# Causal multi-head attention with output projection and a quantised linear layer

A Trainium2 kernel in raw Bass, and a series of changes to it. Each change is traced through the code, then its result is given.

The kernel loops over four batches and, within each, over eight pairs of heads; the tensor, scalar, vector and Pool engines each call `pair_steps` and get the same list of steps for a pair. An `st` step puts transposed scores in one of three `ST` banks, and the scalar and vector engines turn them into the two f16 halves of a unit of `P`. A `pv` step multiplies units of `P` by `V` into one of two `PV` banks; the scalar engine copies part of the bank to `pv_lo`, the vector engine forms `pv_num` and `pv_rec`, and Pool multiplies them into `ost`. Projections and row maxima for the next pair run between these steps through three `WK` banks. Counting semaphores order the engines against one another, and several of them, `pv_full`, `pv_free` and `o_done` among them, are given a start of 2.

## The inputs

The reference program's inputs, by name, type and shape:

~~~text
L0_attn_x: float32 [4, 1024, 1024]
L0_attn_W_qkv: float32 [3072, 1024]
L0_attn_b_qkv: float32 [3072]
L0_attn_W_out: float32 [1024, 1024]
L0_attn_b_out: float32 [1024]
L0_ffn_input2: float32 [1024, 1024]
L0_ffn_scale: float32 []
L0_ffn_scale1: float32 []
~~~

## The kernel

This version passes the check below. Parts that the changes do not touch are left out, as marked.

~~~python
import concourse.bass as bass
from concourse import mybir
from contextlib import ExitStack
B, S, H = 4, 1024, 1024
HEADS, D = 16, 64
PAIRS = HEADS // 2
T = 128
NT = S // T
CH = 512
VW = 2 * D + 2
ST_UNITS = [
    [(0, 0, 512)],
    [(1, 128, 384), (3, 384, 128)],
    [(2, 256, 256), (6, 768, 256)],
    [(0, 512, 512)], [(1, 512, 512)], [(2, 512, 512)], [(3, 512, 512)],
    [(4, 512, 512)],
    [(5, 640, 384), (7, 896, 128)],
]
MAX_UNITS = [
    [(0, 0, 128), (2, 0, 384)],
    [(1, 0, 256), (5, 512, 256)],
    [(3, 0, 512)],
    [(4, 0, 512)],
    [(4, 512, 128), (6, 512, 384)],
    [(5, 0, 512)],
# ... lines 26 to 29 left out
NU = len(ST_UNITS)
SEGS = 4
def block_at(kb, qt):
    for u, parts in enumerate(ST_UNITS):
        off = 0
        for k, q0, w in parts:
            if k == kb and q0 <= qt * T < q0 + w:
                return u, off + qt * T - q0
            off += w
    raise ValueError((kb, qt))
def pair_steps(with_next, first_pair=False):
    proj = [("proj", n, s) for n in range(4) for s in range(SEGS)] if with_next else []
    maxi = []
    if with_next:
        for h in range(2):
            maxi += [("max", h, u) for u in range(NU)] + [("mt", h, 0)]
    out = [("st", 0, 0), ("st", 0, 1)]
    att = [("st", 0, 2), ("st", 0, 3), ("st", 0, 4), ("pv", 0, 0), ("st", 0, 5), ("pv", 0, 1)]
    att += [("st", 0, 6), ("st", 0, 7), ("st", 0, 8), ("st", 1, 0), ("st", 1, 1), ("pv", 0, 2), ("pv", 0, 3)]
    att += [("st", 1, 2), ("st", 1, 3), ("st", 1, 4), ("pv", 1, 0), ("st", 1, 5), ("pv", 1, 1)]
    att += [("st", 1, 6), ("st", 1, 7), ("st", 1, 8)]
    tail = [("pv", 1, 2), ("pv", 1, 3)]
    while att or proj:
        if proj:
            out.append(proj.pop(0))
        if att:
            out.append(att.pop(0))
    k = 0
    for m in maxi:
        out.append(m)
        k += 1
        if tail and k in (2, 4, 6, 8):
            out.append(tail.pop(0))
    return out + tail + [("ot", 0, 0), ("ot", 1, 0), ("ot", 2, 0)]
OT_TILES = [(0, 3), (3, 3), (6, 2)]
W_PRO = 1 + 2 * 32
U_X, U_F, U_V = 3 * NT, 2 * NT, 2 * NT
U_NEXT = 4 + 2 * (NU + 1)
U_PAIR = U_NEXT + 3
AT_F = U_X
AT_V = AT_F + U_F
AT_P0 = AT_V + U_V
AT_PAIRS = AT_P0 + U_NEXT
AT_OUT = AT_PAIRS + (PAIRS - 1) * U_PAIR + 3
W_BATCH = AT_OUT + 2 * NT
assert U_PAIR % 3 == 0 and W_BATCH % 3 == 0
SHIFT = 32768.0
NEG = -1.0e30
def block_kernel(nc, x, w_qkv, b_qkv, w_out, b_out, w2, scale, scale1, out):
    fp32, f16, bf16 = mybir.dt.float32, mybir.dt.float16, mybir.dt.bfloat16
    u32 = mybir.dt.uint32
    ALU = mybir.AluOpType
    ACT = mybir.ActivationFunctionType
    AX = mybir.AxisListType
    wqk_d = nc.dram_tensor("wqk_split", (PAIRS, T, 4 * NT * T), f16, kind="Internal").ap()
    wv_d = nc.dram_tensor("wv_split", (NT, T, 2 * NT * T), f16, kind="Internal").ap()
    w2_d = nc.dram_tensor("w2_quantised", (NT, T, H), bf16, kind="Internal").ap()
    y_d = nc.dram_tensor("ffn_part", (B * NT, T, H), fp32, kind="Internal").ap()
# ... lines 88 to 90 left out
    with ctx:
        def sem(name):
            return ctx.enter_context(nc.semaphore(name))
        def small(name, shape, dt):
            return ctx.enter_context(nc.sbuf_tensor(name, shape, dt))
# ... lines 96 to 116 left out
        V = v_r[:, :].bitcast(f16).rearrange("p (t h w) -> p t h w", t=NT, h=HEADS)
        wqk = w_r[:, :].bitcast(f16).rearrange("p (s q l k f) -> p s q l k f", s=2, q=2, l=2, k=NT)
        w2q = w_r[:, :].bitcast(bf16).rearrange("p (k n) -> p k n", k=NT)
        P = p_r[:, :].bitcast(f16).rearrange("p (u l q) -> p u l q", u=NU, l=2)
        xq = p_r[:, 0:4096].bitcast(bf16).rearrange("p (k t) -> p k t", k=NT)
        OT = o_r[:, :].bitcast(f16).rearrange("p (l g t) -> p l g t", l=2, g=PAIRS)
        WV = o_r[:, :].bitcast(f16).rearrange("p (g l k f) -> p g l k f", g=NT, l=2, k=NT)
        WO = wo_r[:, :].bitcast(f16).rearrange("p (l k n) -> p l k n", l=2, k=NT)
        stk = s_r[:, :].bitcast(f16).rearrange("p (r w t) -> p r w t", r=2, w=8)
        QA = [[stk[:, r, 2 * h, :] for h in range(2)] for r in range(2)]
        QB = [[stk[:, r, 2 * h + 1, :] for h in range(2)] for r in range(2)]
        KA = [[stk[:, r, 4 + h, :] for h in range(2)] for r in range(2)]
        KB = [[stk[:, r, 6 + h, :] for h in range(2)] for r in range(2)]
# ... lines 130 to 143 left out
        def s_(name, n=1):
            if name not in col:
                col[name] = (sum(w for _, w in col.values()), n)
            a, w = col[name]
            return sc[:, a:a + w]
        WK = [ctx.enter_context(nc.psum_tensor(f"work{i}", [T, CH], fp32)) for i in range(3)]
        ST = [ctx.enter_context(nc.psum_tensor(f"scores{i}", [T, CH], fp32)) for i in range(3)]
        PV = [ctx.enter_context(nc.psum_tensor(f"pv{i}", [T, CH], fp32)) for i in range(2)]
        work_full = sem("work_full")
        work_hi = sem("work_hi")
        work_free = sem("work_free")
        st_full = sem("st_full")
        st_exp = sem("st_exp")
        st_free = sem("st_free")
        pv_full = sem("pv_full")
        pv_half = sem("pv_half")
        pv_free = sem("pv_free")
        o_done = sem("o_done")
        m_ready = sem("m_ready")
        stage_dma = [sem(f"stage_dma{i}") for i in range(2)]
        m_dma = [sem(f"m_dma{i}") for i in range(2)]
# ... lines 165 to 188 left out
        class Chain:
            def __init__(self, eng, s):
                self.eng, self.s, self.base, self.n = eng, s, 0, 0
            def step(self, ins):
                ins.then_inc(self.s, 1)
                self.n += 1
                self.eng.wait_ge(self.s, self.base + self.n)
        def until(eng, s, value):
            eng.wait_ge(s, value)
            eng.sem_inc(held, 1)
        block = ctx.enter_context(nc.Block())
        @block.sync
        def _(sp):
# ... lines 202 to 204 left out
            for g in range(4):
                src = w_qkv[g * 1024:(g + 1) * 1024, :] if g < 3 else w_out
                for i in range(NT):
                    sp.dma_start(raw[8 * g + i], src[i * T:(i + 1) * T, :]).then_inc(raw_dma[g], 16)
            with sp.Fori(0, NT) as t:
                until(sp, w2_st, t * 16)
# ... lines 211 to 225 left out
            def stacks(n, r, k):
                s, c = n % 2, slice((n % 2) * CH, (n % 2) * CH + CH)
                until(sp, work_free, k)
                for h in range(2):
                    hi, lo = stage[D * h:D * h + D, s, 0, :], stage[D * h:D * h + D, s, 1, :]
                    if n < 2:
                        todo = [(QA[r][h][0:D, c], hi), (QA[r][h][D:T, c], hi), (QB[r][h][0:D, c], lo)]
                    else:
                        todo = [(KA[r][h][0:D, c], hi), (KA[r][h][D:T, c], lo), (KB[r][h][0:D, c], hi)]
                    for dst, src in todo:
                        sp.dma_start(dst, src).then_inc(stage_dma[s], 16)
            def max_rows(h, r, k):
                until(sp, work_free, k)
                for part in range(2):
                    sp.dma_start(QB[r][h][D + part:D + part + 1, :], m_hl[:, h, part, :]).then_inc(m_dma[h], 16)
            with sp.Fori(0, B) as b:
                base = b * W_BATCH + W_PRO
# ... lines 243 to 251 left out
                    sp.dma_start(xt[t % 2], x_t[b * NT + t, :, :]).then_inc(x_dma[t % 2], 16)
                until(sp, work_free, base + 3 + U_X)
                sp.dma_start(bout, b_out.rearrange("(a n) -> a n", a=1).to_broadcast((T, H)))\
                  .then_inc(bout_dma, 16)
                for t in range(NT):
                    if t >= 2:
                        until(sp, work_free, base + 3 + AT_F + 2 * (t - 1))
                    sp.dma_start(xt[t % 2], x_t[b * NT + t, :, :]).then_inc(xf_dma[t % 2], 16)
                    if t >= 1:
                        for half in range(2):
                            until(sp, work_free, base + 3 + AT_F + 2 * (t - 1) + half + 1)
                            sp.dma_start(y_d[b * NT + t - 1, :, half * CH:(half + 1) * CH], yst[half])\
                              .then_inc(y_st[half], 16)
                for half in range(2):
                    until(sp, work_free, base + 3 + AT_F + 2 * (NT - 1) + half + 1)
                    sp.dma_start(y_d[b * NT + NT - 1, :, half * CH:(half + 1) * CH], yst[half])\
                      .then_inc(y_st[half], 16)
                until(sp, work_full, base + AT_V)
                for s in range(2):
                    sp.dma_start(w_r[:, 2048 * s:2048 * s + 2048].bitcast(f16), wqk_d[s, :, :])\
                      .then_inc(w_dma[s], 16)
                for half in range(2):
                    until(sp, y_st[half], (b + 1) * NT * 16)
                for n in range(4):
                    stacks(n, 0, base + 3 + AT_P0 + n + 1)
                for h in range(2):
                    max_rows(h, 0, base + 3 + AT_P0 + 4 + (h + 1) * (NU + 1))
                def pair(p, r, with_next, load):
                    at = base + 3 + AT_PAIRS + p * U_PAIR
                    if load:
                        sp.dma_start(w_r[:, 2048 * r:2048 * r + 2048].bitcast(f16), wqk_d[p + 2, :, :])\
                          .then_inc(w_dma[r], 16)
                    if with_next:
                        until(sp, st_full, (b * PAIRS + p) * 2 * NU)
                        for n in range(4):
                            stacks(n, 1 - r, at + n + 1)
                        for h in range(2):
                            max_rows(h, 1 - r, at + 4 + (h + 1) * (NU + 1))
                with sp.Fori(0, PAIRS // 2 - 1) as j:
                    for r in range(2):
                        pair(2 * j + r, r, True, True)
                pair(PAIRS - 2, 0, True, False)
                until(sp, st_full, (b * PAIRS + PAIRS - 1) * 2 * NU)
                for t in range(NT):
                    if t >= 2:
                        until(sp, out_st[t % 2], b * 64 + 16 * (t // 2))
                    sp.dma_start(xt[t % 2], y_d[b * NT + t, :, :]).then_inc(y_dma[t % 2], 16)
                    if t >= 1:
                        until(sp, work_free, base + 3 + AT_OUT + 2 * t)
                        sp.dma_start(out_t[b * NT + t - 1, :, :], xt[(t - 1) % 2]).then_inc(out_st[(t - 1) % 2], 16)
                until(sp, work_free, base + 3 + AT_OUT + 2 * NT)
                sp.dma_start(out_t[b * NT + NT - 1, :, :], xt[1]).then_inc(out_st[1], 16)
            for s in range(2):
                until(sp, out_st[s], B * 64)
        @block.tensor
        def _(pe):
            def transposes(n, free, srcs, idt, out_of):
                pe.wait_ge(work_free, free)
                for i, s in enumerate(srcs):
                    ins = pe.transpose(out_of(i), s, idt)
                ins.then_inc(work_full, 1)
            pe.wait_ge(consts, 5)
            pe.wait_ge(misc_dma, 48)
            pe.wait_ge(work_free, 1)
            pe.transpose(WK[0][:, 0:24], ost[0:24, 0, :], ident[0:24, 0:24]).then_inc(work_full, 1)
            order = list(range(24, 32))
            for p in range(PAIRS):
                order += [p, 8 + p, 16 + p]
            for i, t in enumerate(order):
                pe.wait_ge(raw_dma[t // 8], 16 * NT)
                for g in range(2):
# ... lines 323 to 325 left out
                    for k in range(4):
                        ins = pe.transpose(bank[:, k * T:(k + 1) * T],
                                           raw[t][:, (4 * g + k) * T:(4 * g + k + 1) * T], ident[:, :])
                    ins.then_inc(work_full, 1)
            with pe.Fori(0, B) as b:
                base = b * W_BATCH + W_PRO
                for t in range(NT):
                    pe.wait_ge(xn_ready, b * NT + t + 1)
                    for g in range(2):
                        n = W_PRO + 3 * t + g
                        pe.wait_ge(work_free, base + 3 * t + g + 1)
                        for k in range(4):
                            ins = pe.transpose(WK[n % 3][:, k * T:(k + 1) * T],
                                               xt[t % 2][:, (4 * g + k) * T:(4 * g + k + 1) * T], ident[:, :])
                        ins.then_inc(work_full, 1)
                    n = W_PRO + 3 * t + 2
                    pe.wait_ge(work_free, base + 3 * t + 3)
                    pe.wait_ge(q_done, NT + b * NT + t + 1)
                    tb = WK[n % 3][:, :].bitcast(bf16)
                    for k in range(NT):
                        ins = pe.transpose(tb[:, k * T:(k + 1) * T], xqt[:, k * T:(k + 1) * T], identb[:, :])
                    ins.then_inc(work_full, 1)
                pe.wait_ge(w2q_dma, (b + 1) * 16)
                pe.wait_ge(work_free, base + 3 + U_X)
                for t in range(NT):
                    for half in range(2):
# ... lines 352 to 354 left out
                        for k in range(NT):
                            ins = pe.matmul(bank[:, :], xq[:, k, t * T:(t + 1) * T],
                                            w2q[:, k, half * CH:(half + 1) * CH],
                                            start=(k == 0), stop=(k == NT - 1))
                        ins.then_inc(work_full, 1)
                pe.wait_ge(wv_dma, (b + 1) * 16)
                for t in range(NT):
# ... lines 362 to 371 left out
                def proj(n, seg, s, k0, free):
                    bank = WK[(W_PRO + k0) % 3]
                    kind, c = n // 2, n % 2
                    if seg == 0:
                        pe.wait_ge(work_free, free + 1)
                    for k in range(seg * NT // SEGS, (seg + 1) * NT // SEGS):
                        for i, (lw, lx) in enumerate(((0, 0), (0, 1), (1, 0))):
                            ins = pe.matmul(bank[:, :], wqk[:, s, kind, lw, k, :],
                                            xs[:, lx, k, c * CH:(c + 1) * CH],
                                            start=(k == 0 and i == 0), stop=(k == NT - 1 and i == 2))
                    if seg == SEGS - 1:
                        ins.then_inc(work_full, 1)
                def maxima(h, u, r, k0, free):
                    bank = WK[(W_PRO + k0) % 3]
                    pe.wait_ge(work_free, free + 1)
                    off = 0
                    for qt, k, w in MAX_UNITS[u]:
# ... lines 389 to 395 left out
                        off += w
                    ins.then_inc(work_full, 1)
                def max_transpose(h, k0, free, ready):
                    bank = WK[(W_PRO + k0) % 3]
                    pe.wait_ge(work_free, free + 1)
                    pe.wait_ge(m_ready, ready)
                    pe.transpose(bank[0:NT, 0:T], m_neg[:, h, :], ident[:, :]).then_inc(work_full, 1)
                at = base + AT_P0
                pe.wait_ge(w_dma[0], b * (PAIRS // 2) * 16 + 16)
# ... lines 405 to 415 left out
                def pair(p, r, with_next, turn):
                    at = base + AT_PAIRS + p * U_PAIR
                    gp = b * PAIRS + p
                    k0 = 0
                    waited = False
                    for kind, a, c in pair_steps(with_next):
                        if kind == "st":
                            if c == 0:
                                pe.wait_ge(m_dma[a], 32 + (gp + 1) * 32)
                            n = a * NU + c
                            bank = ST[n % 3]
                            pe.wait_ge(st_free, gp * 2 * NU + n + 1)
                            off = 0
                            for kb, q0, w in ST_UNITS[c]:
                                pe.matmul(bank[:, off:off + w], KA[r][a][:, kb * T:(kb + 1) * T],
                                          QA[r][a][:, q0:q0 + w], start=True, stop=False)
                                ins = pe.matmul(bank[:, off:off + w], KB[r][a][0:D + 2, kb * T:(kb + 1) * T],
                                                QB[r][a][0:D + 2, q0:q0 + w], start=False, stop=True)
                                if kb * T >= q0:
                                    ins = pe.matmul(bank[:, off:off + T], maskb[:, :], identb[:, :],
                                                    start=False, stop=True, skip_group_check=True)
                                off += w
                            ins.then_inc(st_full, 1)
                        elif kind == "pv":
                            n = a * 4 + c
                            head = 2 * p + a
                            bank = PV[n % 2]
                            pe.wait_ge(st_free, 3 + (gp * 2 + a) * NU + (3 if c < 2 else NU))
                            pe.wait_ge(pv_free, gp * 8 + n + 1)
                            for i in range(2):
                                qt = 2 * c + i
                                o = i * (2 * D + 1)
                                for kb in range(qt + 1):
                                    u, q = block_at(kb, qt)
# ... lines 450 to 452 left out
                                    ins = pe.matmul(bank[:, o:o + D + 1], P[:, u, 1, q:q + T],
                                                    V[:, kb, head, 0:D + 1], start=False, stop=(kb == qt),
                                                    skip_group_check=True)
                            ins.then_inc(pv_full, 1)
                        elif kind == "proj":
                            if a == 0 and c == 0:
# ... lines 459 to 462 left out
                        elif kind == "max":
                            if not waited:
                                for s in range(2):
                                    pe.wait_ge(stage_dma[s], 96 + (gp + 2) * 192)
                                waited = True
                            maxima(a, c, 1 - r, AT_PAIRS + k0, at + k0)
                            k0 += 1
# ... lines 470 to 472 left out
                        elif kind == "ot":
                            if a == 0:
                                pe.wait_ge(o_done, 2 + (gp + 1) * 8)
                            t0, m = OT_TILES[a]
                            bank = WK[(W_PRO + AT_PAIRS + k0) % 3]
                            pe.wait_ge(work_free, at + k0 + 1)
                            for i in range(m):
                                ins = pe.transpose(bank[:, i * T:(i + 1) * T], ost[:, t0 + i, :], ident[:, :])
                            ins.then_inc(work_full, 1)
                            k0 += 1
                with pe.Fori(0, PAIRS // 2 - 1) as j:
# ... lines 484 to 487 left out
                for t in range(NT):
                    for half in range(2):
                        k0 = AT_OUT + 2 * t + half
                        bank = WK[(W_PRO + k0) % 3]
                        if t == 0 and half == 0:
                            pe.wait_ge(work_free, base + 3 + AT_OUT)
                        pe.wait_ge(work_free, base + k0 + 1)
                        for k in range(PAIRS):
                            for i, (lo, lw) in enumerate(((0, 0), (0, 1), (1, 0))):
                                ins = pe.matmul(bank[:, :], OT[:, lo, k, t * T:(t + 1) * T],
                                                WO[:, lw, k, half * CH:(half + 1) * CH],
                                                start=(k == 0 and i == 0), stop=(k == PAIRS - 1 and i == 2))
                        ins.then_inc(work_full, 1)
        @block.scalar
        def _(act):
            act.wait_ge(sc_ready, 1)
            order = [(3, i) for i in range(8)]
            for p in range(PAIRS):
                order += [(0, p), (1, p), (2, p)]
            for i, (m, p) in enumerate(order):
                for g in range(2):
# ... lines 509 to 511 left out
                    if m == 3:
                        if i == 0 and g == 0:
                            act.wait_ge(w2_st, 16 * NT)
                        dst = WO[:, 0, 4 * g:4 * g + 4, p * T:(p + 1) * T]
                    elif m == 2:
                        if p >= 4:
                            act.wait_ge(wv_st[p % 4], 16 * (p // 4))
                        dst = wv_stage[:, p % 4, 0, 4 * g:4 * g + 4, :]
                    else:
                        if p >= 2:
                            act.wait_ge(wqk_st[p % 2], 16 * (p // 2))
                        dst = wqk[:, p % 2, m, 0, 4 * g:4 * g + 4, :]
                    act.activation(dst, src, ACT.Copy, scale=s_("w_s", 4)[:, m:m + 1]).then_inc(work_hi, 1)
            with act.Fori(0, B) as b:
                base = b * W_BATCH + W_PRO
                for t in range(NT):
                    for g in range(2):
                        n = W_PRO + 3 * t + g
                        act.wait_ge(work_full, base + 3 * t + g + 1)
                        act.activation(xs[:, 0, 4 * g:4 * g + 4, t * T:(t + 1) * T],
                                       WK[n % 3][:, :].rearrange("p (k f) -> p k f", k=4), ACT.Copy)\
                           .then_inc(work_hi, 1)
                for t in range(NT):
                    for half in range(2):
                        k0 = AT_V + 2 * t + half
                        act.wait_ge(work_full, base + k0 + 1)
                        act.activation(V[:, t, 8 * half:8 * half + 8, 0:D],
                                       WK[(W_PRO + k0) % 3][:, :].rearrange("p (h d) -> p h d", d=D),
                                       ACT.Copy, scale=s_("c_v")).then_inc(work_hi, 1)
                def proj(n, full, k0, gp, pair_col):
                    bank, s, kind = WK[(W_PRO + k0) % 3], n % 2, n // 2
                    act.wait_ge(work_full, full)
                    until(act, stage_dma[s], 96 + gp * 192 + (n // 2) * 96)
                    c = s_("c_q") if kind == 0 else s_("c_k")
                    bs = bias[:, kind, pair_col]
                    act.activation(stage[:, s, 0, :], bank[:, :], ACT.Identity, bias=bs, scale=c)
                    act.activation(bank[:, :], bank[:, :], ACT.Identity, bias=bs, scale=c).then_inc(work_hi, 1)
                def max_rows(h, full, k0, gp):
                    act.wait_ge(work_full, full)
                    act.wait_ge(m_dma[h], 32 + gp * 32)
                    act.activation(m_hl[:, h, 0, :], WK[(W_PRO + k0) % 3][0:NT, 0:T], ACT.Copy,
                                   scale=1.0 / SHIFT).then_inc(work_hi, 1)
# ... lines 554 to 559 left out
                def pair(p, r, with_next):
                    at = base + AT_PAIRS + p * U_PAIR
                    gp = b * PAIRS + p
                    k0 = 0
                    for kind, a, c in pair_steps(with_next):
                        if kind == "st":
                            n = a * NU + c
                            bank = ST[n % 3]
                            act.wait_ge(st_full, gp * 2 * NU + n + 1)
                            if c == 0:
                                act.wait_ge(pv_full, (gp * 2 + a) * 4)
                            if c == 2:
                                act.wait_ge(pv_full, 2 + (gp * 2 + a) * 4)
                            act.activation(P[:, c, 0, :], bank[:, :], ACT.Exp, scale=s_("e_s"))
                            act.activation(bank[:, :], bank[:, :], ACT.Exp, scale=s_("e_s")).then_inc(st_exp, 1)
                        elif kind == "pv":
                            n = a * 4 + c
                            act.wait_ge(pv_full, 2 + gp * 8 + n + 1)
                            act.wait_ge(pv_free, gp * 8 + n + 1)
                            src = PV[n % 2][:, 0:2 * (2 * D + 1)].rearrange("p (i w) -> p i w", i=2)
                            act.activation(pv_lo[:, n % 2, :, :], src[:, :, D + 1:2 * D + 1], ACT.Copy)\
                               .then_inc(pv_half, 1)
                        elif kind == "proj":
                            if c == SEGS - 1:
                                nxt = p + 1
                                proj(a, at + k0 + 1, AT_PAIRS + k0, gp + 1, slice(nxt, nxt + 1)
                                     if isinstance(nxt, int) else bass.ds(nxt, 1))
                                k0 += 1
                        elif kind == "max":
                            k0 += 1
                        elif kind == "mt":
                            max_rows(a, at + k0 + 1, AT_PAIRS + k0, gp + 1)
                            k0 += 1
                        elif kind == "ot":
                            t0, m = OT_TILES[a]
                            until(act, work_full, at + k0 + 1)
                            cp = slice(p, p + 1) if isinstance(p, int) else bass.ds(p, 1)
                            act.activation(OT[:, 0, p, t0 * T:(t0 + m) * T],
                                           WK[(W_PRO + AT_PAIRS + k0) % 3][:, 0:m * T], ACT.Identity,
                                           bias=bias[:, 2, cp]).then_inc(work_hi, 1)
                            k0 += 1
# ... lines 601 to 605 left out
        HI_PRO = 64
        HI_X, HI_V, HI_NEXT = 2 * NT, 2 * NT, 6
        HI_PAIR = HI_NEXT + 3
        HI_BATCH = HI_X + HI_V + HI_NEXT + (PAIRS - 1) * HI_PAIR + 3
        @block.vector
        def _(v):
            me = Chain(v, dve)
            def quantise_dve(k, src, scale_ap, y, m, q):
                me.step(v.tensor_scalar(y, src, scale_ap, None, ALU.mult))
                me.step(v.tensor_scalar(m.bitcast(u32), y.bitcast(u32), 0x7F800000, None, ALU.bitwise_and))
                v.tensor_scalar(m, m, 2.0 ** -6, 1.5 * 2.0 ** 20, ALU.max, ALU.mult).then_inc(q_m, 1)
                v.wait_ge(q_q, k)
                v.tensor_scalar(y, q, 2.0 ** 119 * 1.125, 0.0, ALU.mult, ALU.mult).then_inc(q_z, 1)
            v.memset(m_part[:, :, :, :], NEG)
            v.sem_inc(work_free, 3)
            v.sem_inc(st_free, 3)
            v.sem_inc(pv_full, 2)
            v.sem_inc(pv_free, 2)
            v.sem_inc(stage_dma[0], 96)
            v.sem_inc(stage_dma[1], 96)
            v.sem_inc(m_dma[0], 32)
            v.sem_inc(m_dma[1], 32)
            rmx = s_("rmx", 8)
            mx = s_("mx", 7)
            for g in range(4):
# ... lines 631 to 635 left out
                me.step(v.tensor_reduce(mx[:, g:g + 1], rmx, AX.X, ALU.max))
            v.wait_ge(work_full, 1)
            me.step(v.tensor_copy(bias[:, :, :].rearrange("p a n -> p (a n)"), WK[0][:, 0:24]))
            v.tensor_reduce(mx[:, 4:6], bias[:, 0:2, :], AX.X, ALU.max, apply_absolute_value=True)\
             .then_inc(work_free, 1)
            v.tensor_reduce(mx[:, 6:7], bias[:, 2, :], AX.X, ALU.max, apply_absolute_value=True)\
             .then_inc(mx_ready, 1)
            v.wait_ge(gmax, 1)
            g = s_("g", 7)
            bd, eb, ew, e1, e2 = s_("bd", 3), s_("eb", 3), s_("ew", 4), s_("e1", 1), s_("e2", 1)
            me.step(v.tensor_scalar(g, g, 2.0 ** -100, 2.0 ** 100, ALU.max, ALU.min))
            me.step(v.tensor_scalar(g[:, 0:2], g[:, 0:2], 2.0 ** -20, None, ALU.max))
            me.step(v.scalar_tensor_tensor(out=bd, in0=g[:, 0:3], scalar=1024.0, in1=g[:, 4:7],
                                           op0=ALU.mult, op1=ALU.add))
            me.step(v.tensor_scalar(eb.bitcast(u32), bd.bitcast(u32), 0x7F800000, None, ALU.bitwise_and))
            me.step(v.tensor_scalar(ew.bitcast(u32), g[:, 0:4].bitcast(u32), 0x7F800000, None, ALU.bitwise_and))
            def power(dst, src, e):
                return v.tensor_scalar(dst.bitcast(u32), src.bitcast(u32), -1.0, float((254 + e) << 23),
                                       ALU.mult, ALU.add)
# ... lines 655 to 671 left out
            me.n_pro = me.n
            v.tensor_scalar(s_("scale_x"), s_("scale"), 2.0 ** -10, None, ALU.mult).then_inc(sc_ready, 1)
            with v.Fori(0, NT) as t:
                me.base, me.n = me.n_pro + t * 2, 0
# ... lines 676 to 699 left out
            PER_X = 5
            with v.Fori(0, B) as b:
# ... lines 702 to 729 left out
                for t in range(NT):
                    v.wait_ge(xb_ready, b * NT + t + 1)
                    for half in range(2):
                        k0 = AT_F + 2 * t + half
                        v.wait_ge(work_full, base + k0 + 1)
                        v.wait_ge(y_st[half], (b * NT + t) * 16)
                        v.scalar_tensor_tensor(out=yst[half], in0=WK[(W_PRO + k0) % 3][:, :],
                                               scalar=s_("c_f"), in1=xt[t % 2][:, half * CH:(half + 1) * CH],
# ... lines 738 to 747 left out
                def proj(n, k0, hi_n):
                    v.wait_ge(work_hi, hi_n)
                    v.tensor_tensor(stage[:, n % 2, 1, :], WK[(W_PRO + k0) % 3][:, :], stage[:, n % 2, 0, :],
                                    ALU.subtract).then_inc(work_free, 1)
                def maxima(h, u, k0, full):
                    v.wait_ge(work_full, full)
                    off = 0
                    for qt, k, w in MAX_UNITS[u]:
                        ins = v.tensor_reduce(m_part[:, h, qt, k // CH:k // CH + 1],
                                              WK[(W_PRO + k0) % 3][:, off:off + w], AX.X, ALU.max)
                        off += w
                    ins.then_inc(work_free, 1)
                    if u == NU - 1:
                        v.wait_ge(work_free, full + 3)
                        v.tensor_reduce(m_neg[:, h, :], m_part[:, h, :, :], AX.X, ALU.max,
                                        negate=True).then_inc(m_ready, 1)
                def max_rows(h, k0, hi_n):
                    v.wait_ge(work_hi, hi_n)
                    v.scalar_tensor_tensor(out=m_hl[:, h, 1, :], in0=WK[(W_PRO + k0) % 3][0:NT, 0:T],
                                           scalar=1.0 / SHIFT, in1=m_hl[:, h, 0, :],
                                           op0=ALU.mult, op1=ALU.subtract).then_inc(work_free, 1)
# ... lines 769 to 777 left out
                def pair(p, r, with_next):
                    at = base + AT_PAIRS + p * U_PAIR
                    hn = h0 + HI_NEXT + p * HI_PAIR
                    gp = b * PAIRS + p
                    k0 = his = 0
                    for kind, a, c in pair_steps(with_next):
                        if kind == "st":
                            n = a * NU + c
                            v.wait_ge(st_exp, gp * 2 * NU + n + 1)
                            v.tensor_tensor(P[:, c, 1, :], ST[n % 3][:, :], P[:, c, 0, :],
                                            ALU.subtract).then_inc(st_free, 1)
                        elif kind == "pv":
                            n = a * 4 + c
                            src = PV[n % 2][:, 0:2 * (2 * D + 1)].rearrange("p (i w) -> p i w", i=2)
                            v.wait_ge(o_done, gp * 8 + n + 1)
                            v.wait_ge(pv_half, gp * 8 + n + 1)
                            v.reciprocal(pv_rec[:, n % 2, :, :], src[:, :, D:D + 1])
                            v.tensor_tensor(pv_num[:, n % 2, :, :], src[:, :, 0:D], pv_lo[:, n % 2, :, :],
                                            ALU.add).then_inc(pv_free, 1)
                        elif kind == "proj":
                            if c == SEGS - 1:
                                his += 1
                                proj(a, AT_PAIRS + k0, hn + his)
                                k0 += 1
                        elif kind == "max":
                            maxima(a, c, AT_PAIRS + k0, at + k0 + 1)
                            k0 += 1
                        elif kind == "mt":
                            his += 1
                            max_rows(a, AT_PAIRS + k0, hn + his)
                            k0 += 1
                        elif kind == "ot":
                            his += 1
                            t0, m = OT_TILES[a]
                            v.wait_ge(work_hi, hn + his)
                            cp = slice(p, p + 1) if isinstance(p, int) else bass.ds(p, 1)
                            v.scalar_tensor_tensor(out=OT[:, 1, p, t0 * T:(t0 + m) * T],
                                                   in0=WK[(W_PRO + AT_PAIRS + k0) % 3][:, 0:m * T],
                                                   scalar=bias[:, 2, cp], in1=OT[:, 0, p, t0 * T:(t0 + m) * T],
                                                   op0=ALU.add, op1=ALU.subtract).then_inc(work_free, 1)
                            k0 += 1
# ... lines 819 to 823 left out
                for t in range(NT):
                    for half in range(2):
                        k0 = AT_OUT + 2 * t + half
                        v.wait_ge(work_full, base + k0 + 1)
                        v.wait_ge(y_dma[t % 2], b * 64 + 16 * (t // 2 + 1))
                        y = xt[t % 2][:, half * CH:(half + 1) * CH]
# ... lines 830 to 832 left out
        def _(g):
            me = Chain(g, pool)
            g.sem_inc(o_done, 2)
            g.memset(s_("half"), -0.5).then_inc(consts, 1)
            me.step(g.memset(ident[:, :], 0.0))
            g.affine_select(out=ident[:, :], in_=ident[:, :], compare_op=ALU.not_equal, fill=1.0, base=0,
                            pattern=[[-1, T]], channel_multiplier=1).then_inc(consts, 1)
            me.step(g.memset(identb[:, :], 0.0))
            g.affine_select(out=identb[:, :], in_=identb[:, :], compare_op=ALU.not_equal, fill=1.0, base=0,
                            pattern=[[-1, T]], channel_multiplier=1).then_inc(consts, 1)
            me.step(g.memset(maskb[:, :], 0.0))
            g.affine_select(out=maskb[:, :], in_=maskb[:, :], compare_op=ALU.is_ge, fill=NEG, base=0,
                            pattern=[[-1, T]], channel_multiplier=1).then_inc(consts, 2)
            g.wait_ge(mx_ready, 1)
            g.partition_all_reduce(s_("g", 7), s_("mx", 7), T, bass.bass_isa.ReduceOp.max).then_inc(gmax, 1)
            def quantise_pool(k, y, m, q, dst):
                g.wait_ge(q_m, k)
                me.step(g.tensor_tensor(y, y, m, ALU.add))
                g.tensor_tensor(q, y, m, ALU.subtract).then_inc(q_q, 1)
                g.wait_ge(q_z, k)
                g.tensor_tensor(dst, q, y, ALU.add).then_inc(q_done, 1)
            n_pro = me.n
            with g.Fori(0, NT) as t:
                me.base, me.n = n_pro + t, 0
                g.wait_ge(w2_st, t * 16)
                quantise_pool(t + 1, w2y, w2m, w2q32, w2b[0])
            with g.Fori(0, B) as b:
                base = b * W_BATCH + W_PRO
                me.base, me.n = n_pro + NT + b * NT, 0
                for t in range(NT):
                    g.wait_ge(var_ready, b * NT + t + 1)
                    g.tensor_tensor(s_("rstd"), s_("var"), s_("half"), ALU.pow).then_inc(rstd_ready, 1)
                    g.wait_ge(work_full, base + 3 * t)
                    quantise_pool(NT + b * NT + t + 1, qy, qm, qq, xqt)
                g.wait_ge(bout_dma, (b + 1) * 16)
                for t in range(NT):
                    g.wait_ge(xf_dma[t % 2], b * 64 + 16 * (t // 2 + 1))
                    g.tensor_tensor(xt[t % 2], xt[t % 2], bout, ALU.add).then_inc(xb_ready, 1)
                def pair(p, r, with_next):
                    gp = b * PAIRS + p
                    for kind, a, c in pair_steps(with_next):
                        if kind == "pv":
                            n = a * 4 + c
                            g.wait_ge(pv_free, 2 + gp * 8 + n + 1)
                            if n == 0:
                                g.wait_ge(work_full, base + AT_PAIRS + p * U_PAIR)
                            dst = ost[:, 2 * c:2 * c + 2, a * D:(a + 1) * D]
                            g.tensor_tensor(dst, pv_num[:, n % 2, :, :],
                                            pv_rec[:, n % 2, :, :].to_broadcast((T, 2, D)),
                                            ALU.mult).then_inc(o_done, 1)
                with g.Fori(0, PAIRS // 2 - 1) as j:
                    for r in range(2):
                        pair(2 * j + r, r, True)
                pair(PAIRS - 2, 0, True)
                pair(PAIRS - 1, 1, False)
_INS = ['L0_attn_x', 'L0_attn_W_qkv', 'L0_attn_b_qkv', 'L0_attn_W_out', 'L0_attn_b_out',
        'L0_ffn_input2', 'L0_ffn_scale', 'L0_ffn_scale1']
_OUTS = [((B, S, H), 'float32')]
def kernel(**inputs):
# ... lines 892 to 897 left out
    for name in _INS:
# ... lines 899 to 902 left out
        args.append(nc.dram_tensor(f"in_{name}_dram", a.shape, _mybir.dt.from_np(a.dtype), kind="ExternalInput").ap())
    for i, (shape, dtype) in enumerate(_OUTS):
        dt = _mybir.dt.from_np(_np.dtype(dtype))
        args.append(nc.dram_tensor(f"out_{i}_dram", shape, dt, kind="ExternalOutput").ap())
# ... lines 907 to 911 left out
~~~

## The check

Each version is built for the chip and then run in the instruction-level simulator with its race detector on. The run must end, and the outputs must be finite and agree with the reference within bounds. A version can fail by a data race (a PSUM bank conflict among them), a semaphore race, a deadlock, NaN or inf, wrong values, a read of memory that it has not written, or a refusal by the build. The simulator fills memory that was never written with NaN and refuses most reads of bytes that still belong to an earlier tile.

## Change 1, to the kernel above

~~~diff
--- before.py
+++ after.py
@@ -16,6 +16,7 @@
     [(4, 512, 512)],
     [(5, 640, 384), (7, 896, 128)],
 ]
+MASKED = {0: (0, 1, 512), 1: (0, 2, 384), 2: (0, 2, 256), 7: (0, 1, 512), 8: (0, 2, 384)}
 MAX_UNITS = [
     [(0, 0, 128), (2, 0, 384)],
     [(1, 0, 256), (5, 512, 256)],
@@ -44,11 +45,9 @@
         for h in range(2):
             maxi += [("max", h, u) for u in range(NU)] + [("mt", h, 0)]
     out = [("st", 0, 0), ("st", 0, 1)]
-    att = [("st", 0, 2), ("st", 0, 3), ("st", 0, 4), ("pv", 0, 0), ("st", 0, 5), ("pv", 0, 1)]
-    att += [("st", 0, 6), ("st", 0, 7), ("st", 0, 8), ("st", 1, 0), ("st", 1, 1), ("pv", 0, 2), ("pv", 0, 3)]
-    att += [("st", 1, 2), ("st", 1, 3), ("st", 1, 4), ("pv", 1, 0), ("st", 1, 5), ("pv", 1, 1)]
-    att += [("st", 1, 6), ("st", 1, 7), ("st", 1, 8)]
-    tail = [("pv", 1, 2), ("pv", 1, 3)]
+    att = [("st", 0, u) for u in range(2, NU)] + [("st", 1, 0), ("pv", 0, 0), ("pv", 0, 1), ("st", 1, 1)]
+    att += [("pv", 0, 2), ("pv", 0, 3)] + [("st", 1, u) for u in range(2, NU)]
+    tail = [("pv", 1, 0), ("pv", 1, 1), ("pv", 1, 2), ("pv", 1, 3)]
     while att or proj:
         if proj:
             out.append(proj.pop(0))
~~~

The change reorders the `st` and `pv` steps in `pair_steps`, puts all four second-head `pv` steps in `tail`, and adds the table `MASKED`, which the printed code does not read. Two things are to be checked: whether no engine's waits form a cycle around `("st", 1, 0)` and the first head's `pv` steps, and whether the `pv_full` waits keep each unit of `P` until its last reader finishes.

The scalar engine reaches `("st", 1, 0)` before the first head's `pv` steps and waits for `pv_full` at `(gp * 2 + a) * 4`. Two of those counts are the initial ones, so only `("pv", 0, 0)` and `("pv", 0, 1)` of this pair must finish. On the tensor engine these need `st_free` through unit 2 of head 0 and `pv_free` through the preceding pair, all from steps listed before `("st", 1, 0)`. `("pv", 0, 2)` needs step 0 freed, and by then the scalar wait is met. No circle forms.

By `block_at`, units 0 and 1 are read only at `c` 0 and 1, unit 2 at 1 and 3, units 3 to 8 at 2 and 3. The `c == 0` wait covers the preceding head's first two steps before units 0 and 1 are rewritten; the `c == 2` wait, `2 + (gp * 2 + a) * 4`, covers all four before units 2 to 8. The vector engine writes its half of a unit after `st_exp`, so the same waits hold it back.

Verdict: it passes the check.

Result: the version passed the check.

## Change 2, to the kernel above

~~~diff
--- before.py
+++ after.py
@@ -568,8 +568,6 @@
                             act.wait_ge(st_full, gp * 2 * NU + n + 1)
                             if c == 0:
                                 act.wait_ge(pv_full, (gp * 2 + a) * 4)
-                            if c == 2:
-                                act.wait_ge(pv_full, 2 + (gp * 2 + a) * 4)
                             act.activation(P[:, c, 0, :], bank[:, :], ACT.Exp, scale=s_("e_s"))
                             act.activation(bank[:, :], bank[:, :], ACT.Exp, scale=s_("e_s")).then_inc(st_exp, 1)
                         elif kind == "pv":
~~~

The change removes the scalar engine's wait on `pv_full` before it writes unit 2 of `P`. Two things are to be checked: whether the `st_full` wait for that unit implies that the previous head's `pv` matmuls have finished reading it, and whether the remaining `c == 0` wait and the step order protect every other unit of `P` across heads and pairs.

The scalar wait `gp * 2 * NU + n + 1` on `st_full` is met when the last matmul of that very `st` step completes. Ahead of `("st", 1, 2)` the tensor engine's list has all four `pv` steps of head 0, ending in `("pv", 0, 3)`; ahead of `("st", 0, 2)` it has the whole preceding pair, `tail` included. The Trainium skill's page "TensorE: Matmul & The Clock Gate" states that matmuls complete in program order. Unit 2 is read at `c` 1 and 3 of the preceding head, so both readers are finished when `st_full` arrives.

Units 0 and 1 are read at `c` 0 and 1, and `("pv", 0, 1)` precedes `("st", 0, 6)`, well before `("st", 1, 0)`; the `c == 0` wait, from a start of 2, asks for the same two steps. Units 3 to 8 are read at `c` 2 and 3 and rewritten after `("st", 1, 2)`. Between pairs, `tail` ends before the next `("st", 0, 0)`. The vector half of each unit follows `st_exp`, which the scalar engine raises behind its `st_full` wait.

Verdict: it passes the check.

Result: the version passed the check.

## Change 3, on top of change 1

~~~diff
--- before.py
+++ after.py
@@ -16,7 +16,6 @@
     [(4, 512, 512)],
     [(5, 640, 384), (7, 896, 128)],
 ]
-MASKED = {0: (0, 1, 512), 1: (0, 2, 384), 2: (0, 2, 256), 7: (0, 1, 512), 8: (0, 2, 384)}
 MAX_UNITS = [
     [(0, 0, 128), (2, 0, 384)],
     [(1, 0, 256), (5, 512, 256)],
@@ -788,9 +787,10 @@
                         elif kind == "pv":
                             n = a * 4 + c
                             src = PV[n % 2][:, 0:2 * (2 * D + 1)].rearrange("p (i w) -> p i w", i=2)
+                            v.wait_ge(pv_full, gp * 8 + n + 1)
                             v.wait_ge(o_done, gp * 8 + n + 1)
+                            v.reciprocal(pv_rec[:, n % 2, :, :], src[:, :, D:D + 1])
                             v.wait_ge(pv_half, gp * 8 + n + 1)
-                            v.reciprocal(pv_rec[:, n % 2, :, :], src[:, :, D:D + 1])
                             v.tensor_tensor(pv_num[:, n % 2, :, :], src[:, :, 0:D], pv_lo[:, n % 2, :, :],
                                             ALU.add).then_inc(pv_free, 1)
                         elif kind == "proj":
~~~

The change deletes the table `MASKED`, adds a vector wait on `pv_full`, and issues `reciprocal` before the wait on `pv_half`. Two things are to be checked: whether `pv_rec[:, n % 2]` has been consumed by the Pool engine before `reciprocal` rewrites it, and whether the waits and the order in `pair_steps` ensure that `PV[n % 2]` holds step `n`'s finished sums when `reciprocal` reads it.

Pool reads `pv_rec[:, n % 2]` and then raises `o_done`, which starts at 2. The wait for `gp * 8 + n + 1` still precedes `reciprocal`, so step `n - 2` has been consumed and `pv_rec` is safe.

The list has `("st", 1, 0)` before `("pv", 0, 0)`. The scalar engine enters that unit only at `pv_full` 4 in the first pair, which from a start of 2 means steps 0 and 1 are finished, and the vector engine has passed its `st_exp` wait. At `n` = 0, `PV[0]` holds finished sums.

The scalar copy into `pv_lo` follows that unit on its queue and reads `PV[0]`. The vector engine's `st_exp` wait reaches only the exponential before it. The new wait asks for `pv_full` 1 and the kept one for `o_done` 1, neither of which the copy raises; `pv_half`, which it raises, is awaited after `reciprocal`. Two engines read one bank over 128 partitions unordered, a collision by the Trainium skill's page "PSUM — Partial Sum Buffer". At `n` = 2 the low `pv_full` count also exposes the matmuls, but step 0 comes first.

Verdict: it fails with a data race.

Result: the version failed with a data race.

~~~text
PsumBankConflict: PSUM bank conflict (core 0): DVE READ(pv0) and the earlier Activation READ(pv0) both use PSUM bank 6, partitions 0-31, and nothing orders them: the earlier instruction is Activation instruction #131 and engine DVE is only synchronized with Activation instructions through #130. Two engines may not access one 2048-byte PSUM bank within the same 32-partition quadrant at the same time, reads included and whether or not their bytes overlap (here partitions 0-127 on Activation and 0-127 on DVE): the bank is one single-ported RAM per partition and the hardware does not arbitrate. On trn2 the NEFF runs to completion and NRT reports TRAINIUM_NC_ERROR_TYPE_PSUM_COLLISION (NRT_EXEC_COMPLETED_WITH_ERR, code 1004), a colliding read can return corrupted data and a colliding Activation or DVE write is mostly dropped; measured for every pairing of a PE write, an Activation read or write and a DVE read or write in one block, clean across quadrants and across banks. Order the two with a semaphore wait, or put them on different banks. (neuron-cc's scheduler fences such pairs, in a pass concourse does not run; Tile serializes the accesses to each PSUM bank.)
[cut]
~~~

## Change 4, on top of change 2

~~~diff
--- before.py
+++ after.py
@@ -572,7 +572,7 @@
                             act.activation(bank[:, :], bank[:, :], ACT.Exp, scale=s_("e_s")).then_inc(st_exp, 1)
                         elif kind == "pv":
                             n = a * 4 + c
-                            act.wait_ge(pv_full, 2 + gp * 8 + n + 1)
+                            act.wait_ge(pv_full, gp * 8 + n + 1)
                             act.wait_ge(pv_free, gp * 8 + n + 1)
                             src = PV[n % 2][:, 0:2 * (2 * D + 1)].rearrange("p (i w) -> p i w", i=2)
                             act.activation(pv_lo[:, n % 2, :, :], src[:, :, D + 1:2 * D + 1], ACT.Copy)\
~~~

The change lowers by two the `pv_full` count that the scalar engine awaits before copying part of `PV[n % 2]` into `pv_lo`. Two things are to be checked: whether the new count, given the starting value of `pv_full`, is reached only after step `n`'s matmuls have finished, and whether the `pv_free` wait holds back the write to `pv_lo` until the vector engine has read its earlier contents.

`v.sem_inc(pv_full, 2)` starts `pv_full` at 2 and the tensor engine adds one at the end of each `pv` step, so step `n` is finished at `gp * 8 + n + 3`. The lowered wait asks for `gp * 8 + n + 1`, the value for step `n - 2`. At `n` = 1 of the first pair it asks for 2, met from the start.

`pv_free` starts at 2 as well; its wait means the vector engine has finished step `n - 2` and read that slot of `pv_lo`. The slot is safe, but at `n` = 1 this wait also passes at once.

After `("st", 0, 5)` the scalar engine has that unit's two 512-column exponentials before its copy. The tensor engine has `("proj", 1, 1)`, six 512-column matmuls, then step 1's seven key blocks. Nothing holds the copy behind them, and `PV[1]` has had no earlier use, so the copy reads columns never written. Step 0 lacks the same order, but there the scalar engine runs two 512-column projection activations against three short blocks, and `PV[0]` is filled.

Verdict: it reads memory that it has not written, or goes out of bounds.

Result: the version read memory that it had not written, or went out of bounds.

~~~text
RuntimeError: Attempt to read data for psum tensor pv1 (id: 8) accessed memory that's partially uninitialized
~~~
